# A change to a kernel

A Trainium2 kernel in raw Bass. Each change is traced through the code before it is run; then its result is given, and at the end why.

## The inputs

From the reference program:

~~~python
kernel_name = 'mk_seq_postln_d1_jaxref_r8_17b564'
~~~

The reference program's inputs, by name, type and shape:

~~~text
L0_attn_x: float32 [16, 512, 128]
L0_attn_Wz: float32 [128, 256]
L0_attn_Win: float32 [128, 648]
L0_attn_Wzg: float32 [256, 512]
L0_attn_Wout: float32 [512, 128]
L0_attn_dt_bias: float32 [8]
L0_attn_A_log: float32 [8]
L0_attn_D_param: float32 [8]
L0_ffn_P_w: float32 [64, 128]
L0_ffn_U1: float32 [12, 64]
L0_ffn_U2: float32 [12, 64]
L0_ffn_U3: float32 [12, 64]
L0_ffn_W1: float32 [12, 512, 128]
L0_ffn_W2: float32 [12, 128, 512]
L0_ffn_b2: float32 [12, 128]
~~~

## The kernel

This version passes the check below. Parts that the changes do not touch are left out, as marked.

~~~python
from contextlib import ExitStack
import numpy as np
import concourse.bass as bass
from concourse import mybir
F32 = mybir.dt.float32
F32R = mybir.dt.float32r
I32 = mybir.dt.int32
U32 = mybir.dt.uint32
ALU = mybir.AluOpType
ACT = mybir.ActivationFunctionType
AX = mybir.AxisListType
P = 128
D = 128
NB, T = 16, 512
NC = T // P
H, HD, NS = 8, 64, 64
NQ = H // 2
DI = H * HD
DZ = 2 * D
NK = DZ // P
E, TOPK = 12, 3
HID = 512
NH = HID // P
NG = E * D // T
EG = E // NG
NR = 3
WCOLS = 32
B2ROW = E * NC
LN_EPS = 1e-5
LOG_EXP = "natural_log_exp_and_others"
MIX_USES = (
# ... lines 32 to 39 left out
MIX_USE = {u[0]: n for n, u in enumerate(MIX_USES)}
NX = 2
class Batch:
    def __init__(self, reg, off):
        self.reg, self.off = reg, off
    def prev(self):
        return Batch(self.reg, self.off - 1)
# ... lines 47 to 54 left out
def layer_program(nc, x, Wz, Win, Wzg, Wout, dt_bias, A_log, D_param, P_w, U1T, U2T, U3T, W1T, W2T, b2, out):
    ctx = ExitStack()
    with ctx:
        def sb(name, shape, dt=F32):
            return ctx.enter_context(nc.sbuf_tensor(name, shape, dt))
# ... lines 60 to 70 left out
        ident = ident4[:, 0:P]
# ... lines 72 to 74 left out
        x_in = sb("x_in", [P, NC, D])
        xT = sb("xT", [P, T])
        xT_hi, xT_lo = sb("xT_hi", [P, T], F32R), sb("xT_lo", [P, T], F32R)
        BT, CT = sb("BT", [P, T]), sb("CT", [P, T])
# ... lines 79 to 81 left out
        Gh = [sb(f"Gh{n}", [P, NC, P]) for n in range(2)]
        Wt = sb("Wt", [P, 2, 2 * T])
        S, St = sb("S", [P, NC - 1, NQ * HD]), sb("St", [P, NQ * HD])
# ... lines 85 to 87 left out
        seg_b = [sb(f"seg_b{n}", [P, T]) for n in range(2)]
# ... lines 89 to 98 left out
        rows = sb("rows", [P, P])
        row_b = [sb(f"row_b{n}", [P, T]) for n in range(2)]
        dw_dram = nc.dram_tensor("dw_rows", (E, T), F32, kind="Internal").ap()
        dA_dram = nc.dram_tensor("dA_rows", (H, T), F32, kind="Internal").ap()
        cum_dram = nc.dram_tensor("cum_rows", (H, T), F32, kind="Internal").ap()
# ... lines 104 to 106 left out
        acc = sb("acc", [P, NC, D])
# ... lines 108 to 110 left out
        lg = fbuf[:, 3, 0:NC * NR * E].rearrange("p (g e) -> p g e", e=E)
# ... lines 112 to 118 left out
        xb = [ctx.enter_context(nc.psum_tensor(f"mix_bank{n}", [P, T], F32)) for n in range(NX)]
        hb = [ctx.enter_context(nc.psum_tensor(f"exp_bank{n}", [P, T], F32)) for n in range(NH)]
        rb = ctx.enter_context(nc.psum_tensor("turn_bank", [P, T], F32))
        unit = ctx.enter_context(nc.psum_tensor("unit_bank", [P, T], F32))
        prods = {}
        def product(name, n, step=1):
            prods[name] = Product(ctx.enter_context(nc.semaphore(name)), name, n, step)
        for name, n in dict(
            ps_xT=1, xT=1, xT_lo=1, ps_dtB=1, dt_raw=1, dt_v=15, dt_s=2, dt_q=1, a_split=1, ps_BC=1, BC=1,
            ps_z=NK, tanh=NK, silu=NK, silu_hi=NK, silu_lo=NK, ps_X=NC, Xd=NC, ps_zg=NQ, zg=NQ,
            ps_dA=1, dA=1, ecum=1, ps_G=1, Gm=1, ps_ends=1, ends=1, end_dt=1, Xde=NC - 1,
            ps_st=2, state=NC - 1, st_tmp=NC - 2, ctd=NQ, scan=H, G_dt=H, G_skip=H, W=H,
            ps_yq=NQ, gated=NQ, ps_out=1, v=1,
            ln1_v=7, ln1_s=2, x1=1, ps_x1T=1, x1T=1, ps_lg=1, lg=1, rt_v=8, rt_s=1, dw=1, ps_dwT=1, dwT=1,
            xw=E, xw_hi=E, xw_lo=E, ps_h=E - 1, ps_h_full=NH, gelu=NH,
            gelu_hi=NH, gelu_lo=NH // 2, gelu_lo_v=NH // 2, ps_b2=1, acc=1,
            ps_y=NC * NG, comb=NC * (E + 1), ln2_v=7, ln2_s=2, o=1,
        ).items():
            product(name, n)
        product("x_in", 1, 16)
        product("stored", 1, 16)
        product("dw_out", 1, 16)
        product("rates_out", 2, 16)
        for n in range(2):
            product(f"row_in{n}", E // 2, 16)
            product(f"seg_in{n}", H // 2, 16)
            product(f"ctd_in{n}", NQ, 16)
        sems = {n: ctx.enter_context(nc.semaphore("set_" + n)) for n in
                ("win", "wz", "wzg", "wbdt", "small", "decay_par", "ring0", "ring1", "ring2", "ring3",
                 "late0", "late1", "late2", "late3", "late4", "b2_in", "w_hi", "w_lo0", "w_lo1",
                 "ident", "masks", "cast", "chain", "alog", "neg_a", "ps_r", "router", "pad", "zero")}
        waited = {}
        def wait(eng, name, b, k=None):
            p = prods[name]
            v = b.off * p.n * p.step + (p.n if k is None else k) * p.step
            seen = waited.setdefault(id(eng), {})
            if (b.reg is None and v <= 0) or seen.get(name, -10**9) >= v:
                return
            seen[name] = v
            eng.wait_ge(p.sem, v if b.reg is None else b.reg * (p.n * p.step) + v)
            if eng is SP:
                alone(SP)
        def alone(eng):
            eng.nop(nofuse=True)
        def sig(name, ins):
            p = prods[name]
            p.done += 1
            ins.then_inc(p.sem, p.step)
        def link(eng, name, b, ins, count):
            count[0] += 1
            sig(name, ins)
            wait(eng, name, b, count[0])
        def mm3(ps, pairs, start=True, stop=True, before=lambda j: None):
            last = None
            n = len(pairs)
            for j, (s_hi, s_lo, m_hi, m_lo) in enumerate(pairs):
                before(j)
                nc.tensor.matmul(ps, s_hi, m_hi, start=start and j == 0, stop=False)
                nc.tensor.matmul(ps, s_hi, m_lo, start=False, stop=False)
                last = nc.tensor.matmul(ps, s_lo, m_hi, start=False, stop=stop and j == n - 1)
            return last
        def mix_bank(b, use):
            n = MIX_USE[use]
            if n >= NX:
                before, owner = n - NX, b
            else:
                before, owner = max(m for m in range(len(MIX_USES)) if m % NX == n), b.prev()
            name, reader, k = MIX_USES[before]
            wait(nc.tensor, reader, owner.prev() if name == "dwT" else owner, k)
            return xb[n % NX]
        def bank_of(use):
            return xb[MIX_USE[use] % NX]
        tok = lambda c: slice(c * P, (c + 1) * P)
        PE, DVE, AC, PO, SP = nc.tensor, nc.vector, nc.scalar, nc.gpsimd, nc.sync
        NCAST = 7
        mix_stage = Xd[:, :, :].rearrange("p c n -> p (c n)")
        st_win, st_wz = mix_stage[:, 0:648], mix_stage[:, 648:904]
        st_wzg = mix_stage[:, 904:904 + NK * DI].rearrange("p (k n) -> p k n", k=NK)
        def round_rest(n, src, hi, lo, scale=None):
            if scale is None:
                DVE.tensor_copy(hi, src).then_inc(sems["chain"], 1)
            DVE.wait_ge(sems["chain"], n)
            if scale is None:
                DVE.tensor_tensor(lo, src, hi.bitcast(F32), ALU.subtract).then_inc(sems["cast"], 1)
            else:
                DVE.scalar_tensor_tensor(lo, src, scale, hi.bitcast(F32), ALU.mult, ALU.subtract).then_inc(sems["cast"], 1)
        def setup(eng):
            if eng is SP:
                SP.dma_start(x_in[:, :, :], x[0].rearrange("(c p) d -> p c d", p=P)).then_inc(prods["x_in"].sem, 16)
                SP.dma_start(st_win, Win[:, :]).then_inc(sems["win"], 16)
                SP.dma_start(st_wz, Wz[:, :]).then_inc(sems["wz"], 16)
# ... lines 210 to 220 left out
            if eng is PO:
                PO.memset(ident4[:, :], 0.0).then_inc(sems["ident"], 1)
                PO.wait_ge(sems["ident"], 1)
                PO.affine_select(out=ident4[:, :], in_=ident4[:, :], compare_op=ALU.not_equal, fill=1.0, base=0,
                                 pattern=[[0, NC], [-1, P]], channel_multiplier=1).then_inc(sems["ident"], 1)
                PO.memset(wbdt[:, :], 0.0).then_inc(sems["pad"], 1)
                PO.memset(ut, 0.0).then_inc(sems["pad"], 1)
                PO.memset(b2_sb[:, :], 0.0).then_inc(sems["pad"], 1)
                PO.memset(rows[:, :], 0.0).then_inc(sems["pad"], 1)
                PO.memset(BT[:, :], 0.0).then_inc(sems["pad"], 1)
                PO.memset(cum_t[:, :], 0.0).then_inc(sems["pad"], 1)
# ... lines 232 to 246 left out
            if eng is PE:
                PE.wait_ge(sems["ident"], 2)
            if eng is AC:
                AC.wait_ge(sems["pad"], 6)
        def setup_z(eng):
# ... lines 252 to 255 left out
            if eng is PE:
                PE.wait_ge(sems["cast"], 1)
                PE.wait_ge(sems["wbdt"], 2)
        def setup_zg(eng):
            if eng is AC:
                AC.wait_ge(sems["wzg"], 16)
                AC.activation(wzg_hi[:, :, :], st_wzg, ACT.Copy, scale=0.5).then_inc(sems["chain"], 1)
            if eng is DVE:
                DVE.wait_ge(sems["masks"], 6)
                DVE.wait_ge(sems["ident"], 2)
                DVE.tensor_copy(strict_r[:, :], strict).then_inc(sems["cast"], 1)
                DVE.tensor_copy(iota_e[:, :], iota_i[:, :]).then_inc(sems["cast"], 1)
                DVE.tensor_copy(unit[:, :], ident4[:, :]).then_inc(sems["cast"], 1)
                round_rest(4, st_wzg, wzg_hi[:, :, :], wzg_lo[:, :, :], 0.5)
                DVE.wait_ge(sems["cast"], NCAST)
                DVE.wait_ge(sems["decay_par"], 48)
            if eng is PE:
                PE.wait_ge(sems["cast"], NCAST)
        NW, RING, LATE = 2 * E, 4, 5
        N1 = 14
        late_stage = [acc[:, :, :].rearrange("p c d -> p (c d)"), Gh[0][:, :, :].rearrange("p c t -> p (c t)"),
                      Gh[1][:, :, :].rearrange("p c t -> p (c t)"), seg_b[0][:, :], seg_b[1][:, :]]
        def w_tile(k):
            if k < E:
                return W1T[:, k, :], w1_hi[:, k, :], w1_lo[:, k, :]
            kc, g = divmod(k - E, NG)
            cols = slice(g * T, (g + 1) * T)
            return W2T[kc * P:(kc + 1) * P, cols], w2_hi[:, kc, cols], w2_lo[:, kc, cols]
        def w_stage(k):
            if k < N1:
                return fbuf[:, k % RING, :], sems[f"ring{k % RING}"], 16 * (k // RING + 1)
            return late_stage[(k - N1) % LATE], sems[f"late{(k - N1) % LATE}"], 16 * ((k - N1) // LATE + 1)
        def on_dve(k):
            return k < N1 and k % 2 == 1
        def rests(k):
            return (k + 1) // 2 if on_dve(k) else (k // 2 + 1 if k < N1 else k - N1 // 2 + 1)
        def load_w(eng, ks):
            for k in ks:
                at, landed, n = w_stage(k)
                if eng is SP:
                    old = k - RING if k < N1 else k - LATE
                    if old >= (0 if k < N1 else N1):
                        SP.wait_ge(sems["w_hi"], old + 1)
                        SP.wait_ge(sems["w_lo1" if on_dve(old) else "w_lo0"], rests(old))
                        SP.wait_ge(landed, n - 16)
                    SP.dma_start(at, w_tile(k)[0]).then_inc(landed, 16)
        def split_w(eng, ks):
            for k in ks:
                _, hi, lo = w_tile(k)
                at, landed, n = w_stage(k)
                if eng is AC:
                    AC.wait_ge(landed, n)
                    AC.copy(hi, at).then_inc(sems["w_hi"], 1)
                if eng is (DVE if on_dve(k) else PO):
                    eng.wait_ge(sems["w_hi"], k + 1)
                    eng.tensor_tensor(lo, at, hi.bitcast(F32), ALU.subtract).then_inc(sems["w_lo1" if on_dve(k) else "w_lo0"], 1)
                if k + RING < N1:
                    load_w(eng, [k + RING])
        def load_b2(eng):
            if eng is SP:
                for c in range(NC):
                    SP.dma_start(b2_sb[B2ROW + c:B2ROW + E * NC:NC, c, :], b2[:, :]).then_inc(sems["b2_in"], 16)
        def late_free(eng):
            if eng is SP:
                wait(SP, "W", Batch(None, 0))
                wait(SP, "scan", Batch(None, 0))
        def late_over(eng):
            if eng is SP:
                SP.wait_ge(sems["w_lo0"], rests(NW - 1))
        def first_weights_ready(eng):
            if eng in (PE, DVE, AC):
                eng.wait_ge(sems["w_lo0"], rests(N1 - 2))
                eng.wait_ge(sems["w_lo1"], rests(N1 - 1))
                eng.wait_ge(sems["w_hi"], N1)
        def second_weights_ready(eng):
            if eng is PE:
                PE.wait_ge(sems["b2_in"], 16 * NC)
            if eng in (PE, AC, DVE):
                eng.wait_ge(sems["w_lo0"], rests(NW - 1))
        def neg_a_ready(eng):
            if eng is AC:
                AC.wait_ge(sems["decay_par"], 48)
# ... lines 338 to 342 left out
                PO.wait_ge(sems["neg_a"], 1)
        def router_product(eng):
            if eng is PE:
                PE.wait_ge(sems["small"], 16 * 5)
                PE.wait_ge(sems["pad"], 6)
                PE.matmul(rb[:, 0:NR * E], pw, ut[:, 0:NR * E], start=True, stop=True).then_inc(sems["ps_r"], 1)
            if eng is DVE:
                DVE.wait_ge(sems["ps_r"], 1)
                DVE.tensor_copy(router[:, :], rb[:, 0:NR * E]).then_inc(sems["router"], 1)
        def mix_x(eng, b):
            if eng is PE:
                wait(PE, "x_in", b)
                ps = mix_bank(b, "xT")
                for c in range(NC):
                    last = PE.transpose(ps[:, tok(c)], x_in[:, c, :], ident[:, :])
                sig("ps_xT", last)
            if eng is AC:
                wait(AC, "ps_xT", b)
                wait(AC, "ps_yq", b.prev())
                AC.copy(xT_hi[:, :], bank_of("xT")[:, :])
                sig("xT", AC.copy(xT[:, :], bank_of("xT")[:, :]))
            if eng is DVE:
                wait(DVE, "xT", b)
                wait(DVE, "ps_yq", b.prev())
                sig("xT_lo", DVE.tensor_tensor(xT_lo[:, :], xT[:, :], xT_hi[:, :].bitcast(F32), ALU.subtract))
        def mix_dt(eng, b):
            if eng is PE:
                wait(PE, "xT", b)
                ps = mix_bank(b, "dtB")
                for c in range(NC):
                    last = PE.matmul(ps[:, c * P:c * P + NS + H], xT[:, tok(c)], wbdt[:, :], start=True, stop=True)
                sig("ps_dtB", last)
            ps = bank_of("dtB")[:, :].rearrange("p (c n) -> p c n", c=NC)
            e, u, den, one, m, q = (dt_s[:, n, :] for n in range(6))
            flat = delta[:, :, :].rearrange("p c h -> p (c h)")
            if eng is AC:
                wait(AC, "ps_dtB", b)
                wait(AC, "ps_st", b.prev())
                AC.copy(B_tok[:, :, :], ps[:, :, 0:NS])
                wait(AC, "G_dt", b.prev())
                sig("dt_raw", AC.copy(delta[:, :, :], ps[:, :, NS:NS + H]))
        def mix_step(eng, b):
# ... lines 385 to 395 left out
            if eng is PO:
# ... lines 397 to 423 left out
                sig("a_split", PO.tensor_tensor(a_lo[:, :, :], a, a_hi[:, :, :].bitcast(F32), ALU.subtract))
        def mix_bc(eng, b):
            if eng is PE:
                wait(PE, "xT_lo", b)
                ps = mix_bank(b, "BC")
                sig("ps_BC", mm3(ps[:, :], [(wbc_hi[:, :], wbc_lo[:, :], xT_hi[:, :], xT_lo[:, :])]))
            if eng is AC:
                wait(AC, "ps_BC", b)
                wait(AC, "ps_G", b.prev())
                wait(AC, "ctd", b.prev())
                AC.copy(BT[0:NS, :], bank_of("BC")[0:NS, :])
                AC.copy(CT[0:NS, :], bank_of("BC")[NS:2 * NS, :])
                sig("BC", AC.copy(CT[NS:2 * NS, :], bank_of("BC")[NS:2 * NS, :]))
        def mix_load_next(eng, b):
            if eng is SP:
                wait(SP, "ps_xT", b)
                wait(SP, "x1", b)
                sig("x_in", SP.dma_start(x_in[:, :, :], x_rows(Batch(b.reg, b.off + 1))))
        def x_rows(b):
            return x[b.index()].rearrange("(c p) d -> p c d", p=P) if b.reg is None else \
                x[bass.ds(b.index(), 1), :, :].rearrange("o (c p) d -> p (o c) d", p=P)
        def out_rows(b):
            return out[b.index()].rearrange("(c p) d -> p c d", p=P) if b.reg is None else \
                out[bass.ds(b.index(), 1), :, :].rearrange("o (c p) d -> p (o c) d", p=P)
        def mix_z(eng, b):
            for k in range(NK):
                if eng is PE:
                    wait(PE, "xT_lo", b)
                    ps = mix_bank(b, f"z{k}")
                    w = slice(k * P, (k + 1) * P)
                    sig("ps_z", mm3(ps[:, :], [(wz_hi[:, w], wz_lo[:, w], xT_hi[:, :], xT_lo[:, :])]))
                if eng is AC:
                    wait(AC, "ps_z", b, k + 1)
                    wait(AC, "ps_yq", b.prev())
                    sig("tanh", AC.activation(silu[:, k, :], bank_of(f"z{k}")[:, :], ACT.Tanh, scale=0.5))
                if eng is DVE:
                    wait(DVE, "tanh", b, k + 1)
                    sig("silu", DVE.scalar_tensor_tensor(silu[:, k, :], silu[:, k, :], 1.0, bank_of(f"z{k}")[:, :],
                                                         ALU.add, ALU.mult))
        def mix_silu_split(eng, b):
            for k in range(NK):
                if eng is AC:
                    wait(AC, "silu", b, k + 1)
                    wait(AC, "ps_y", b.prev().prev())
                    sig("silu_hi", AC.copy(sp_hi[:, k, :], silu[:, k, :]))
                if eng is PO:
                    wait(PO, "silu_hi", b, k + 1)
                    sig("silu_lo", PO.tensor_tensor(sp_lo[:, k, :], silu[:, k, :], sp_hi[:, k, :].bitcast(F32),
                                                    ALU.subtract))
        def mix_X(eng, b, cs):
            for c in cs:
                if eng is PE:
                    ps = mix_bank(b, f"X{c}")
                    sig("ps_X", mm3(ps[:, :], [(xT_hi[:, tok(c)], xT_lo[:, tok(c)], wx_hi[:, :], wx_lo[:, :])]))
                if eng is DVE:
                    wait(DVE, "ps_X", b, c + 1)
                    wait(DVE, "ps_yq", b.prev())
                    sig("Xd", DVE.tensor_copy(Xd[:, c, :], bank_of(f"X{c}")[:, :]))
        def mix_zg(eng, b):
            for q in range(NQ):
                if eng is PE:
                    wait(PE, "silu_lo", b)
                    ps = mix_bank(b, f"zg{q}")
                    w = slice(q * P, (q + 1) * P)
                    sig("ps_zg", mm3(ps[:, :], [(wzg_hi[:, k, w], wzg_lo[:, k, w], sp_hi[:, k, :], sp_lo[:, k, :])
                                                for k in range(NK)]))
                if eng is AC:
                    wait(AC, "ps_zg", b, q + 1)
                    wait(AC, "ps_out", b.prev())
                    sig("zg", AC.copy(zg[:, q, :], bank_of(f"zg{q}")[:, :]))
        R1 = slice(0, H * NC)
        def mix_rates(eng, b):
            if eng is PE:
                wait(PE, "a_split", b)
                ps = mix_bank(b, "rates")
                sig("ps_dA", PE.transpose(ps[R1, 0:P], a_rows[:, :, :].rearrange("p h c -> p (h c)"), ident[:, :]))
            if eng is AC:
                wait(AC, "ps_ends", b)
                wait(AC, "ecum", b.prev())
                wait(AC, "rates_out", b.prev())
                sig("dA", AC.activation(dA_t[R1, :], bank_of("rates")[R1, 0:P], ACT.Exp))
            if eng is DVE:
                wait(DVE, "dA", b)
                wait(DVE, "rates_out", b.prev())
                sig("ecum", DVE.tensor_tensor_scan(cum_t[R1, :], dA_t[R1, :], upper[R1, P - 1:P].to_broadcast([H * NC, P]),
                                                   1.0, ALU.mult, ALU.mult))
            if eng is SP:
                wait(SP, "dA", b)
                wait(SP, "scan", b.prev())
                sig("rates_out", SP.dma_start(dA_dram.rearrange("h (c t) -> (h c) t", t=P)[:, 1:P], dA_t[R1, 1:P]))
                wait(SP, "ecum", b)
                wait(SP, "ctd", b.prev())
                sig("rates_out", SP.dma_start(cum_dram.rearrange("h (c t) -> (h c) t", t=P), cum_t[R1, :]))
                wait(SP, "rates_out", b)
                seg_row(b, 0)
                seg_row(b, 1)
                start_row(b, 0)
                start_row(b, 1)
        def seg_row(b, h):
            sig(f"seg_in{h % 2}", SP.dma_start(seg_b[h % 2][:, :], dA_dram[h].partition_broadcast(P)))
        def start_row(b, q):
            wait(SP, "ps_yq", b if q >= 2 else b.prev(), q - 1 if q >= 2 else None)
            for j in range(2):
                sig(f"ctd_in{q % 2}", SP.dma_start(ctd[j * NS:(j + 1) * NS, q % 2, :],
                                                   cum_dram[2 * q + j, P:T].partition_broadcast(NS)))
        def mix_scores(eng, b):
            if eng is PE:
                wait(PE, "BC", b)
                ps = mix_bank(b, "G")
                for c in range(NC):
                    last = PE.matmul(ps[:, tok(c)], BT[:, tok(c)], CT[:, tok(c)], start=True, stop=True)
                sig("ps_G", last)
            if eng is AC:
                wait(AC, "ps_G", b)
                wait(AC, "G_dt", b.prev())
                sig("Gm", AC.copy(Gm[:, :, :].rearrange("p c t -> p (c t)"), bank_of("G")[:, :]))
        def mix_ends(eng, b):
            if eng is PE:
                wait(PE, "a_split", b)
# ... lines 543 to 570 left out
        def mix_states(eng, b):
            N = NQ * HD
            place = (("st01", 0, 1), ("st01", N, 1), ("st2", 0, 2))
            if eng is PE:
                for c, (use, at, _) in enumerate(place):
                    if c != 1:
                        wait(PE, "Xde", b, 2 if c == 0 else 3)
                        ps = mix_bank(b, use)
                    xv = Xde[:, c, :].rearrange("p (q j n) -> p j q n", j=2, n=HD)
                    for j in range(2):
                        last = PE.matmul(ps[j * NS:(j + 1) * NS, at:at + N].rearrange("p (q n) -> p q n", n=HD),
                                         B_tok[:, c, :], xv[:, j], start=True, stop=True)
                    if c > 0:
                        sig("ps_st", last)
            if eng is DVE:
                for c, (use, at, k) in enumerate(place):
                    ps = bank_of(use)[:, at:at + N]
                    wait(DVE, "ps_st", b, k)
                    wait(DVE, "ps_yq", b.prev())
                    if c == 0:
                        sig("state", DVE.tensor_copy(S[:, 0, :], ps))
                    else:
                        wait(DVE, "state", b, c)
                        sig("st_tmp", DVE.tensor_tensor(
                            St[:, :].rearrange("p (q n) -> p q n", n=HD), S[:, c - 1, :].rearrange("p (q n) -> p q n", n=HD),
                            total[:, c * NQ:(c + 1) * NQ].unsqueeze(2).to_broadcast([P, NQ, HD]), ALU.mult))
                        wait(DVE, "st_tmp", b, c)
                        sig("state", DVE.tensor_tensor(S[:, c, :], St[:, :], ps, ALU.add))
        def mix_score_step(eng, b, h):
            G = Gh[h % 2]
            if eng is AC:
                wait(AC, "Gm", b)
                if h >= 2:
                    wait(AC, "W", b, h - 1)
                else:
                    wait(AC, "W", b.prev())
                for c in range(NC):
                    last = AC.activation(G[:, c, :], Gm[:, c, :], ACT.Copy, scale=delta[:, c, h:h + 1])
                sig("G_dt", last)
        def mix_score_skip(eng, b, h):
            G = Gh[h % 2]
            if eng is DVE:
                wait(DVE, "G_dt", b, h + 1)
                flat = G[:, :, :].rearrange("p c t -> p (c t)")
                sig("G_skip", DVE.scalar_tensor_tensor(flat, unit[:, :], d_b[:, h:h + 1], flat, ALU.mult, ALU.add))
        def mix_decay(eng, b, h):
            q, j = divmod(h, 2)
            W = Wt[:, q % 2, j * T:(j + 1) * T]
            if eng is DVE:
                wait(DVE, f"seg_in{h % 2}", b, h // 2 + 1)
                wait(DVE, "ps_st", b)
                if q >= 2:
                    wait(DVE, "ps_yq", b, q - 1)
                sig("scan", DVE.tensor_tensor_scan(W, seg_b[h % 2][:, :], unit[:, :], 0.0, ALU.mult, ALU.add))
            if eng is SP and h + 2 < H:
                wait(SP, "scan", b, h + 1)
                seg_row(b, h + 2)
            if eng is PO:
                wait(PO, "scan", b, h + 1)
                wait(PO, "G_skip", b, h + 1)
                sig("W", PO.tensor_tensor(W, W, Gh[h % 2][:, :, :].rearrange("p c t -> p (c t)"), ALU.mult))
# ... lines 632 to 686 left out
        def norm_root(eng, b, pre):
            veps, lnv, r0 = (nrm[:, k, :] for k in range(3))
            if eng is AC:
                wait(AC, pre + "_v", b, 3)
                sig(pre + "_s", AC.activation(lnv, veps, ACT.Ln))
                wait(AC, pre + "_s", b, 1)
                sig(pre + "_s", AC.activation(r0, lnv, ACT.Exp, scale=-0.5))
# ... lines 694 to 701 left out
                link(DVE, pre + "_v", b, DVE.tensor_scalar(t0, t1, -0.5, 1.5, ALU.mult, ALU.add), n)
                link(DVE, pre + "_v", b, DVE.tensor_tensor(rstd, r0, t0, ALU.mult), n)
                before_write()
                for c in range(NC):
                    last = DVE.tensor_scalar(dst[:, c, :], src[:, c, :], mv[:, c, 0:1], rstd[:, c:c + 1],
                                             ALU.subtract, ALU.mult)
                sig(done, last)
                wait(DVE, done, b)
        def route_norm(eng, b):
            if eng is DVE:
                wait(DVE, "v", b)
            norm_stats(eng, b, "ln1", x_in)
            if eng is AC:
                AC.preload_act_table_set(LOG_EXP)
            norm_root(eng, b, "ln1")
            norm_apply(eng, b, "ln1", x_in, x1, "x1", lambda: wait(DVE, "acc", b.prev()))
        def route_transpose(eng, b):
            if eng is PE:
                wait(PE, "x1", b)
                wait(PE, "acc", b.prev())
                for c in range(NC):
                    last = PE.transpose(rb[:, tok(c)], x1[:, c, :], ident[:, :])
                sig("ps_x1T", last)
            if eng is AC:
                wait(AC, "ps_x1T", b)
                wait(AC, "ps_lg", b.prev())
                sig("x1T", AC.copy(x1T, rb[:, :]))
        def route_logits(eng, b):
            if eng is PE:
                wait(PE, "x1T", b)
                ps = mix_bank(b, "lg")
                for c in range(NC):
                    last = PE.matmul(ps[:, c * P:c * P + NR * E], x1T[:, tok(c)], router[:, :], start=True, stop=True)
                sig("ps_lg", last)
            if eng is AC:
                wait(AC, "ps_lg", b)
                wait(AC, "gelu_hi", b.prev())
                wait(AC, "gelu_lo", b.prev())
                wait(AC, "gelu_lo_v", b.prev())
                sig("lg", AC.copy(lg[:, :, :].rearrange("p (c r) e -> p c (r e)", c=NC),
                                  bank_of("lg")[:, :].rearrange("p (c n) -> p c n", c=NC)[:, :, 0:NR * E]))
        def route_weights(eng, b):
            NGR = NC * NR
            wide3 = [P, NGR, E]
            if eng is DVE:
                n = [0]
                wait(DVE, "lg", b)
                wait(DVE, "gelu_lo", b.prev())
                alone(DVE)
                for g in range(NGR):
                    last = DVE.max(mx[:, g, :], lg[:, g, :])
                link(DVE, "rt_v", b, last, n)
                alone(DVE)
                for g in range(NGR):
                    last = DVE.max_index(ix[:, g, :], mx[:, g, :], lg[:, g, :])
                link(DVE, "rt_v", b, last, n)
                link(DVE, "rt_v", b, DVE.tensor_tensor(lg[:, :, :], lg[:, :, :], mx[:, :, 0:1].to_broadcast(wide3),
                                                       ALU.subtract), n)
                for k in range(TOPK):
                    last = DVE.tensor_tensor(hot[:, k, :, :], iota_e[:, :].unsqueeze(1).to_broadcast(wide3),
                                             ix[:, :, k:k + 1].to_broadcast(wide3), ALU.is_equal)
                link(DVE, "rt_v", b, last, n)
                link(DVE, "rt_v", b, DVE.tensor_tensor(hot[:, 0], hot[:, 0], hot[:, 1], ALU.add), n)
                link(DVE, "rt_v", b, DVE.tensor_tensor(hot[:, 0], hot[:, 0], hot[:, 2], ALU.add), n)
                wait(DVE, "rt_s", b)
                link(DVE, "rt_v", b, DVE.tensor_tensor(lg[:, :, :], lg[:, :, :], hot[:, 0], ALU.mult), n)
                link(DVE, "rt_v", b, DVE.tensor_reduce(ssum[:, :], lg[:, :, :], AX.X, ALU.add), n)
                wait(DVE, "ps_dwT", b.prev())
                sig("dw", DVE.reciprocal(srec[:, :], ssum[:, :]))
                wait(DVE, "dw", b)
                lv = lg[:, :, :].rearrange("p (c r) e -> p c r e", c=NC)
                rv = srec[:, :].rearrange("p (c r) -> p c r", c=NC)
                cols = dwpad[:, :, :].rearrange("p e c -> p c e")
                for r, dst in ((0, cols[:, :, 0:E]), (1, dw2_new[:, :, :]), (2, cols[:, :, E:2 * E])):
                    last = DVE.tensor_tensor(dst, lv[:, :, r, :], rv[:, :, r:r + 1].to_broadcast([P, NC, E]), ALU.mult)
                sig("dwr", last)
            if eng is AC:
                wait(AC, "rt_v", b, 3)
                sig("rt_s", AC.activation(lg[:, :, :], lg[:, :, :], ACT.Exp))
        def route_rows(eng, b):
            if eng is PE:
                wait(PE, "lg", b)
                wait(PE, "dwr", b)
                alone(PE)
                ps = mix_bank(Batch(b.reg, b.off + 1), "dwT")
                alone(PE)
                sig("ps_dwT", PE.transpose(ps[:, 0:P], dwpad[:, :, :].rearrange("p e c -> p (e c)"), ident[:, :]))
            if eng is AC:
                wait(AC, "ps_dwT", b)
                wait(AC, "ps_b2", b.prev())
                wait(AC, "dw_out", b.prev())
                sig("dwT", AC.copy(rows[:, :], bank_of("dwT")[:, 0:P]))
            if eng is SP:
                wait(SP, "dwT", b)
                wait(SP, "xw", b.prev())
                sig("dw_out", SP.dma_start(dw_dram.rearrange("e (c t) -> (e c) t", t=P), rows[0:E * NC, :]))
                wait(SP, "dw_out", b)
                expert_weight(b, 0)
                expert_weight(b, 1)
        def expert_weight(b, e):
            sig(f"row_in{e % 2}", SP.dma_start(row_b[e % 2][:, :], dw_dram[e].partition_broadcast(P)))
        def expert_prep(eng, b, e):
            expert_row(eng, b, e)
            expert_split(eng, b, e)
        def expert_row(eng, b, e):
            if eng is DVE:
# ... lines 808 to 812 left out
                sig("xw", DVE.tensor_tensor(wide[e % 2], rb[:, :], row_b[e % 2][:, :], ALU.mult))
            if eng is SP and e + 2 < E:
                wait(SP, "xw", b, e + 1)
                expert_weight(b, e + 2)
        def expert_split(eng, b, e):
            at = (e + 2) % NH
            if eng is AC:
                wait(AC, "xw", b, e + 1)
                wait(AC, "ps_y", b.prev())
                if e >= 4:
                    wait(AC, "ps_h", b, e - 3)
                elif e >= 2 and (b.reg is not None or b.off < NB - 1):
                    wait(AC, "ps_zg", Batch(b.reg, b.off + 1))
                sig("xw_hi", AC.copy(sp_hi[:, at, :], wide[e % 2]))
            if eng is PO:
                wait(PO, "xw_hi", b, e + 1)
                sig("xw_lo", PO.tensor_tensor(sp_lo[:, at, :], wide[e % 2], sp_hi[:, at, :].bitcast(F32), ALU.subtract))
        def expert_in(eng, b, e):
            if eng is PE:
                at = (e + 2) % NH
                if e == 0:
                    wait(PE, "comb", b.prev())
                wait(PE, "xw_lo", b, e + 1)
                for hc in range(NH):
                    w = slice(hc * P, (hc + 1) * P)
                    last = mm3(hb[hc][:, :], [(w1_hi[:, e, w], w1_lo[:, e, w], sp_hi[:, at, :], sp_lo[:, at, :])],
                               start=(e == 0), stop=(e == E - 1))
                    if e == E - 1:
                        sig("ps_h_full", last)
                if e < E - 1:
                    sig("ps_h", last)
# ... lines 844 to 866 left out
        def expert_b2(eng, b):
            if eng is PE:
                wait(PE, "dwT", b)
                wait(PE, "xw", b)
                sig("ps_b2", PE.matmul(rb[:, :], rows[:, :], b2_sb[:, :, :].rearrange("p c d -> p (c d)"), start=True, stop=True))
            if eng is DVE:
# ... lines 873 to 875 left out
                sig("acc", DVE.tensor_tensor(acc[:, :, :], rb[:, :].rearrange("p (c d) -> p c d", c=NC), x1, ALU.add))
                wait(DVE, "acc", b)
        def expert_out(eng, b, c, gs=range(NG)):
            per = E + 1
# ... lines 880 to 905 left out
            if eng is DVE and NG - 1 in gs:
                wait(DVE, "comb", b, (c + 1) * per - 1)
                sig("comb", DVE.tensor_tensor(acc[:, c, :], acc[:, c, :], acc_odd[:, :], ALU.add))
                wait(DVE, "comb", b, (c + 1) * per)
        def expert_norm_stats(eng, b):
            if eng is DVE:
                wait(DVE, "comb", b)
            norm_stats(eng, b, "ln2", acc)
        def expert_norm(eng, b):
            norm_apply(eng, b, "ln2", acc, acc, "o", lambda: None)
            store(eng, b)
        def store(eng, b):
            if eng is SP:
                wait(SP, "o", b)
                sig("stored", SP.dma_start(out_rows(b), acc[:, :, :]))
        def experts(eng, b, es, ahead):
            for e in es:
                while ahead[0] <= min(e + 2, E - 1):
                    expert_prep(eng, b, ahead[0])
                    ahead[0] += 1
                expert_in(eng, b, e)
        def body(eng, b, front_next, norm_before=True):
            p, nxt = b.prev(), Batch(b.reg, b.off + 1)
            ahead = [4]
            expert_split(eng, p, 0)
            mix_scores(eng, b)
            mix_silu_split(eng, b)
            mix_rates(eng, b)
            mix_ends(eng, b)
            expert_prep(eng, p, 1)
            expert_in(eng, p, 0)
            mix_X(eng, b, [2])
            if norm_before:
                expert_norm_stats(eng, p.prev())
            mix_zg(eng, b)
            mix_X(eng, b, [3])
            if norm_before:
                norm_root(eng, p.prev(), "ln2")
            expert_prep(eng, p, 2)
            expert_in(eng, p, 1)
            expert_prep(eng, p, 3)
            mix_states(eng, b)
            mix_score_step(eng, b, 0)
            experts(eng, p, [2], ahead)
            mix_score_skip(eng, b, 0)
            mix_decay(eng, b, 0)
            mix_score_step(eng, b, 1)
            e = 3
            for q in range(NQ):
                mix_from_start(eng, b, q)
                experts(eng, p, [e], ahead)
                mix_score_skip(eng, b, 2 * q + 1)
                mix_decay(eng, b, 2 * q + 1)
                if q < NQ - 1:
                    mix_score_step(eng, b, 2 * q + 2)
                if q > 0:
                    mix_y(eng, b, q - 1)
                experts(eng, p, [e + 1], ahead)
                if q == NQ - 1 and norm_before:
                    expert_norm(eng, p.prev())
                e += 2
                if q < NQ - 1:
                    mix_score_skip(eng, b, 2 * q + 2)
                    mix_decay(eng, b, 2 * q + 2)
                    mix_score_step(eng, b, 2 * q + 3)
            experts(eng, p, range(e, E), ahead)
            mix_y(eng, b, NQ - 1)
# ... lines 973 to 990 left out
            if front_next:
                mix_bc(eng, nxt)
                mix_dt(eng, nxt)
            expert_out(eng, p, 3, range(0, 1))
            if front_next:
                mix_z(eng, nxt)
                mix_step(eng, nxt)
            expert_out(eng, p, 3, range(1, NG - 1))
            expert_row(eng, b, 0)
            if front_next:
                mix_X(eng, nxt, [0, 1])
            expert_out(eng, p, 3, range(NG - 1, NG))
        def mixer_alone(eng, b):
            mix_x(eng, b)
            setup_z(eng)
            neg_a_ready(eng)
            mix_bc(eng, b)
            mix_dt(eng, b)
            if eng is PE:
                PE.wait_ge(sems["cast"], 3)
            mix_z(eng, b)
            mix_step(eng, b)
            setup_zg(eng)
            mix_silu_split(eng, b)
            mix_X(eng, b, range(2))
            mix_scores(eng, b)
            if eng is PE:
                PE.wait_ge(sems["masks"], 6)
                PE.wait_ge(sems["cast"], NCAST)
            if eng in (SP, DVE):
                eng.wait_ge(sems["zero"], 16)
            mix_rates(eng, b)
            mix_ends(eng, b)
            mix_X(eng, b, [2])
            split_w(eng, range(0, 4))
            mix_zg(eng, b)
            mix_X(eng, b, [3])
            router_product(eng)
            split_w(eng, range(4, 8))
            mix_states(eng, b)
            mix_score_step(eng, b, 0)
            mix_score_skip(eng, b, 0)
            mix_decay(eng, b, 0)
            mix_score_step(eng, b, 1)
            k = 8
            for q in range(NQ):
                mix_from_start(eng, b, q)
                mix_score_skip(eng, b, 2 * q + 1)
                mix_decay(eng, b, 2 * q + 1)
                if q < NQ - 1:
                    mix_score_step(eng, b, 2 * q + 2)
                    split_w(eng, range(k, k + 2))
                    k += 2
                    mix_score_skip(eng, b, 2 * q + 2)
                    mix_decay(eng, b, 2 * q + 2)
                    mix_score_step(eng, b, 2 * q + 3)
                mix_y(eng, b, q)
            load_w(eng, [N1])
            late_free(eng)
            load_w(eng, range(N1 + 1, N1 + LATE))
            load_b2(eng)
            mix_out(eng, b)
            if eng is PE:
                PE.wait_ge(sems["router"], 1)
            first_weights_ready(eng)
            route_norm(eng, b)
            mix_load_next(eng, b)
            split_w(eng, range(N1, N1 + LATE))
            route_transpose(eng, b)
            route_logits(eng, b)
            load_w(eng, range(N1 + LATE, NW))
            split_w(eng, range(N1 + LATE, NW))
            nxt = Batch(None, 1)
            mix_x(eng, nxt)
            route_weights(eng, b)
            route_rows(eng, b)
            mix_bc(eng, nxt)
            mix_dt(eng, nxt)
            mix_z(eng, nxt)
            mix_step(eng, nxt)
            expert_row(eng, b, 0)
            mix_X(eng, nxt, [0, 1])
        def mixture_alone(eng, b):
            ahead = [4]
            expert_split(eng, b, 0)
            expert_prep(eng, b, 1)
            expert_in(eng, b, 0)
            expert_prep(eng, b, 2)
            expert_in(eng, b, 1)
            expert_prep(eng, b, 3)
            experts(eng, b, [2, 3], ahead)
# ... lines 1082 to 1097 left out
        def program(eng):
# ... lines 1099 to 1108 left out
            if eng is SP:
                wait(SP, "stored", Batch(None, NB - 1))
        product("dwr", 1)
        block = ctx.enter_context(nc.Block())
# ... lines 1113 to 1130 left out
def kernel(L0_attn_x, L0_attn_Wz, L0_attn_Win, L0_attn_Wzg, L0_attn_Wout, L0_attn_dt_bias, L0_attn_A_log,
# ... lines 1132 to 1145 left out
    aps = [nc.dram_tensor("in_" + k, v.shape, mybir.dt.from_np(v.dtype), kind="ExternalInput").ap() for k, v in arrays.items()]
    res = nc.dram_tensor("result", (NB, T, D), F32, kind="ExternalOutput").ap()
# ... lines 1148 to 1151 left out
~~~

## The check

Each version is built for the chip and then run in the instruction-level simulator with its race detector on. The run must end, and the outputs must be finite and agree with the reference within bounds. A version can fail by a data race, a semaphore race, a deadlock, NaN or inf, wrong values, a read of memory that it has not written, or a refusal by the build. The simulator fills memory that was never written with NaN and refuses most reads of bytes that still belong to an earlier tile.

## Change 1, to the kernel above

~~~diff
--- before.py
+++ after.py
@@ -145,7 +145,7 @@
             product(f"ctd_in{n}", NQ, 16)
         sems = {n: ctx.enter_context(nc.semaphore("set_" + n)) for n in
                 ("win", "wz", "wzg", "wbdt", "small", "decay_par", "ring0", "ring1", "ring2", "ring3",
-                 "late0", "late1", "late2", "late3", "late4", "b2_in", "w_hi", "w_lo0", "w_lo1",
+                 "late0", "late1", "late2", "late3", "b2_in", "x_first", "w_hi", "w_lo0", "w_lo1",
                  "ident", "masks", "cast", "chain", "alog", "neg_a", "ps_r", "router", "pad", "zero")}
         waited = {}
         def wait(eng, name, b, k=None):
@@ -184,8 +184,14 @@
             else:
                 before, owner = max(m for m in range(len(MIX_USES)) if m % NX == n), b.prev()
             name, reader, k = MIX_USES[before]
-            wait(nc.tensor, reader, owner.prev() if name == "dwT" else owner, k)
+            if name == "dwT":
+                owner = owner.prev()
+                if owner.reg is None and owner.off == 0:
+                    name, reader, k = MIX_USES[MIX_USE["lg"] - NX]
+            wait(nc.tensor, reader, owner, k)
             return xb[n % NX]
+        def first(b):
+            return b.reg is None and b.off == 0
         def bank_of(use):
             return xb[MIX_USE[use] % NX]
         tok = lambda c: slice(c * P, (c + 1) * P)
@@ -269,11 +275,9 @@
                 round_rest(4, st_wzg, wzg_hi[:, :, :], wzg_lo[:, :, :], 0.5)
                 DVE.wait_ge(sems["cast"], NCAST)
                 DVE.wait_ge(sems["decay_par"], 48)
-            if eng is PE:
-                PE.wait_ge(sems["cast"], NCAST)
-        NW, RING, LATE = 2 * E, 4, 5
-        N1 = 14
-        late_stage = [acc[:, :, :].rearrange("p c d -> p (c d)"), Gh[0][:, :, :].rearrange("p c t -> p (c t)"),
+        NW, RING, LATE = 2 * E, 4, 4
+        N1, NV = 16, 8
+        late_stage = [Gh[0][:, :, :].rearrange("p c t -> p (c t)"),
                       Gh[1][:, :, :].rearrange("p c t -> p (c t)"), seg_b[0][:, :], seg_b[1][:, :]]
         def w_tile(k):
             if k < E:
@@ -286,9 +290,9 @@
                 return fbuf[:, k % RING, :], sems[f"ring{k % RING}"], 16 * (k // RING + 1)
             return late_stage[(k - N1) % LATE], sems[f"late{(k - N1) % LATE}"], 16 * ((k - N1) // LATE + 1)
         def on_dve(k):
-            return k < N1 and k % 2 == 1
+            return k < NV and k % 2 == 1
         def rests(k):
-            return (k + 1) // 2 if on_dve(k) else (k // 2 + 1 if k < N1 else k - N1 // 2 + 1)
+            return (k + 1) // 2 if on_dve(k) else (k // 2 + 1 if k < NV else k - NV // 2 + 1)
         def load_w(eng, ks):
             for k in ks:
                 at, landed, n = w_stage(k)
@@ -324,8 +328,8 @@
                 SP.wait_ge(sems["w_lo0"], rests(NW - 1))
         def first_weights_ready(eng):
             if eng in (PE, DVE, AC):
-                eng.wait_ge(sems["w_lo0"], rests(N1 - 2))
-                eng.wait_ge(sems["w_lo1"], rests(N1 - 1))
+                eng.wait_ge(sems["w_lo0"], rests(N1 - 1))
+                eng.wait_ge(sems["w_lo1"], rests(NV - 1))
                 eng.wait_ge(sems["w_hi"], N1)
         def second_weights_ready(eng):
             if eng is PE:
@@ -349,12 +353,16 @@
             if eng is DVE:
                 DVE.wait_ge(sems["ps_r"], 1)
                 DVE.tensor_copy(router[:, :], rb[:, 0:NR * E]).then_inc(sems["router"], 1)
-        def mix_x(eng, b):
-            if eng is PE:
-                wait(PE, "x_in", b)
+        def mix_x(eng, b, early=False):
+            if eng is PE:
+                if early:
+                    PE.wait_ge(sems["x_first"], 16)
+                else:
+                    wait(PE, "x_in", b)
+                xs = acc if early else x_in
                 ps = mix_bank(b, "xT")
                 for c in range(NC):
-                    last = PE.transpose(ps[:, tok(c)], x_in[:, c, :], ident[:, :])
+                    last = PE.transpose(ps[:, tok(c)], xs[:, c, :], ident[:, :])
                 sig("ps_xT", last)
             if eng is AC:
                 wait(AC, "ps_xT", b)
@@ -708,12 +716,16 @@
                 sig(done, last)
                 wait(DVE, done, b)
         def route_norm(eng, b):
+            route_stats(eng, b)
+            route_scale(eng, b)
+        def route_stats(eng, b):
             if eng is DVE:
                 wait(DVE, "v", b)
             norm_stats(eng, b, "ln1", x_in)
             if eng is AC:
                 AC.preload_act_table_set(LOG_EXP)
             norm_root(eng, b, "ln1")
+        def route_scale(eng, b):
             norm_apply(eng, b, "ln1", x_in, x1, "x1", lambda: wait(DVE, "acc", b.prev()))
         def route_transpose(eng, b):
             if eng is PE:
@@ -729,7 +741,7 @@
         def route_logits(eng, b):
             if eng is PE:
                 wait(PE, "x1T", b)
-                ps = mix_bank(b, "lg")
+                ps = hb[0] if first(b) else mix_bank(b, "lg")
                 for c in range(NC):
                     last = PE.matmul(ps[:, c * P:c * P + NR * E], x1T[:, tok(c)], router[:, :], start=True, stop=True)
                 sig("ps_lg", last)
@@ -739,7 +751,7 @@
                 wait(AC, "gelu_lo", b.prev())
                 wait(AC, "gelu_lo_v", b.prev())
                 sig("lg", AC.copy(lg[:, :, :].rearrange("p (c r) e -> p c (r e)", c=NC),
-                                  bank_of("lg")[:, :].rearrange("p (c n) -> p c n", c=NC)[:, :, 0:NR * E]))
+                                  (hb[0] if first(b) else bank_of("lg"))[:, :].rearrange("p (c n) -> p c n", c=NC)[:, :, 0:NR * E]))
         def route_weights(eng, b):
             NGR = NC * NR
             wide3 = [P, NGR, E]
@@ -783,14 +795,14 @@
                 wait(PE, "lg", b)
                 wait(PE, "dwr", b)
                 alone(PE)
-                ps = mix_bank(Batch(b.reg, b.off + 1), "dwT")
+                ps = hb[1] if first(b) else mix_bank(Batch(b.reg, b.off + 1), "dwT")
                 alone(PE)
                 sig("ps_dwT", PE.transpose(ps[:, 0:P], dwpad[:, :, :].rearrange("p e c -> p (e c)"), ident[:, :]))
             if eng is AC:
                 wait(AC, "ps_dwT", b)
                 wait(AC, "ps_b2", b.prev())
                 wait(AC, "dw_out", b.prev())
-                sig("dwT", AC.copy(rows[:, :], bank_of("dwT")[:, 0:P]))
+                sig("dwT", AC.copy(rows[:, :], (hb[1] if first(b) else bank_of("dwT"))[:, 0:P]))
             if eng is SP:
                 wait(SP, "dwT", b)
                 wait(SP, "xw", b.prev())
@@ -927,24 +939,28 @@
         def body(eng, b, front_next, norm_before=True):
             p, nxt = b.prev(), Batch(b.reg, b.off + 1)
             ahead = [4]
-            expert_split(eng, p, 0)
-            mix_scores(eng, b)
-            mix_silu_split(eng, b)
-            mix_rates(eng, b)
-            mix_ends(eng, b)
+            if norm_before:
+                expert_split(eng, p, 0)
+                mix_scores(eng, b)
+                mix_silu_split(eng, b)
+                mix_rates(eng, b)
+                mix_ends(eng, b)
+            elif eng is PE:
+                wait(PE, "lg", p)
+                wait(PE, "dwT", p)
             expert_prep(eng, p, 1)
             expert_in(eng, p, 0)
-            mix_X(eng, b, [2])
             if norm_before:
+                mix_X(eng, b, [2])
                 expert_norm_stats(eng, p.prev())
-            mix_zg(eng, b)
-            mix_X(eng, b, [3])
-            if norm_before:
+                mix_zg(eng, b)
+                mix_X(eng, b, [3])
                 norm_root(eng, p.prev(), "ln2")
             expert_prep(eng, p, 2)
             expert_in(eng, p, 1)
             expert_prep(eng, p, 3)
-            mix_states(eng, b)
+            if norm_before:
+                mix_states(eng, b)
             mix_score_step(eng, b, 0)
             experts(eng, p, [2], ahead)
             mix_score_skip(eng, b, 0)
@@ -1009,11 +1025,12 @@
             if eng is PE:
                 PE.wait_ge(sems["cast"], 3)
             mix_z(eng, b)
+            setup_zg(eng)
             mix_step(eng, b)
-            setup_zg(eng)
             mix_silu_split(eng, b)
             mix_X(eng, b, range(2))
             mix_scores(eng, b)
+            split_w(eng, range(0, 2))
             if eng is PE:
                 PE.wait_ge(sems["masks"], 6)
                 PE.wait_ge(sems["cast"], NCAST)
@@ -1022,16 +1039,17 @@
             mix_rates(eng, b)
             mix_ends(eng, b)
             mix_X(eng, b, [2])
-            split_w(eng, range(0, 4))
+            split_w(eng, range(2, 4))
             mix_zg(eng, b)
             mix_X(eng, b, [3])
             router_product(eng)
-            split_w(eng, range(4, 8))
+            mix_score_step(eng, b, 0)
+            mix_score_step(eng, b, 1)
             mix_states(eng, b)
-            mix_score_step(eng, b, 0)
             mix_score_skip(eng, b, 0)
             mix_decay(eng, b, 0)
-            mix_score_step(eng, b, 1)
+            split_w(eng, range(4, 8))
+            nxt = Batch(None, 1)
             k = 8
             for q in range(NQ):
                 mix_from_start(eng, b, q)
@@ -1044,32 +1062,50 @@
                     mix_score_skip(eng, b, 2 * q + 2)
                     mix_decay(eng, b, 2 * q + 2)
                     mix_score_step(eng, b, 2 * q + 3)
+                else:
+                    split_w(eng, range(k, N1))
                 mix_y(eng, b, q)
-            load_w(eng, [N1])
+            if eng is SP:
+                SP.dma_start(acc[:, :, :], x_rows(nxt)).then_inc(sems["x_first"], 16)
             late_free(eng)
-            load_w(eng, range(N1 + 1, N1 + LATE))
+            load_w(eng, range(N1, N1 + LATE))
             load_b2(eng)
             mix_out(eng, b)
             if eng is PE:
                 PE.wait_ge(sems["router"], 1)
             first_weights_ready(eng)
-            route_norm(eng, b)
+            if eng is not DVE:
+                mix_x(eng, nxt, True)
+            route_stats(eng, b)
+            if eng is DVE:
+                mix_x(eng, nxt, True)
+            mix_bc(eng, nxt)
+            mix_dt(eng, nxt)
+            route_scale(eng, b)
             mix_load_next(eng, b)
-            split_w(eng, range(N1, N1 + LATE))
             route_transpose(eng, b)
             route_logits(eng, b)
+            split_w(eng, range(N1, N1 + LATE))
             load_w(eng, range(N1 + LATE, NW))
-            split_w(eng, range(N1 + LATE, NW))
-            nxt = Batch(None, 1)
-            mix_x(eng, nxt)
+            if eng is not DVE:
+                mix_z(eng, nxt)
             route_weights(eng, b)
             route_rows(eng, b)
-            mix_bc(eng, nxt)
-            mix_dt(eng, nxt)
-            mix_z(eng, nxt)
+            if eng is DVE:
+                mix_z(eng, nxt)
             mix_step(eng, nxt)
+            mix_silu_split(eng, nxt)
+            mix_X(eng, nxt, [0, 1])
+            mix_scores(eng, nxt)
+            mix_rates(eng, nxt)
+            mix_ends(eng, nxt)
+            mix_X(eng, nxt, [2])
             expert_row(eng, b, 0)
-            mix_X(eng, nxt, [0, 1])
+            expert_split(eng, b, 0)
+            mix_zg(eng, nxt)
+            mix_X(eng, nxt, [3])
+            split_w(eng, range(N1 + LATE, NW))
+            mix_states(eng, nxt)
         def mixture_alone(eng, b):
             ahead = [4]
             expert_split(eng, b, 0)
~~~

### Trace

1. The hunks in order:
   - `sems` drops `late4` and adds `x_first`.
   - `mix_bank` takes another predecessor in place of `dwT` when the owner is batch 0.
   - `setup_zg` loses its PE wait.
   - `LATE` becomes 4, `N1` 16 and `NV` 8; `acc` leaves `late_stage`.
   - `on_dve`, `rests` and `first_weights_ready` follow.
   - `mix_x` may read `acc`.
   - `route_norm` is split in two.
   - Batch 0's `lg` and `dwT` move to `hb[0]` and `hb[1]`.
   - `body` skips much of its front when `norm_before` is false.
   - `mixer_alone` is reordered and runs batch 1's `mix_rates`, `mix_ends`, `mix_zg` and `mix_states` itself.

2. Weight counts. `on_dve` holds for k=1,3,5,7, with rests 1..4. On Pool, k=0,2,4,6 give 1..4, k=8 gives 8-4+1=5, k=15 gives 12 and k=23 gives 20. `first_weights_ready` waits `w_lo0>=12`, `w_lo1>=4`, `w_hi>=16`: exactly tiles 0..15. The splits cover 0-1, 2-3, 4-7, 8-13 (q=0,1,2) and 14-15 (q=3). Ring loads reach k+4=15 at k=11. The counts agree.

3. Does removing PE's `cast` wait expose `wzg_lo`, `strict_r` or `unit`? PE still has `PE.wait_ge(sems["cast"], NCAST)` before `mix_rates`, and `mix_zg` follows it. `mix_X` and `mix_scores` run before it, behind `cast>=3`; of the seven casts, `setup_zg` makes four, so 3 covers every earlier one. On Activation the moved `setup_zg` still follows `mix_z`. Closed on the printed lines.

4. Batch 0's `lg` in `hb[0]` and `dwT` in `hb[1]`: could `expert_in(p, 0)` overwrite them before Activation reads them? `body` adds `wait(PE, "lg", p)` and `wait(PE, "dwT", p)` before `expert_in` when `norm_before` is false. `lg`'s four matmuls each use `start=True` without accumulation and `dwT` is one transpose, so the cleared bits in that bank, as the Trainium skill's PSUM page describes them, do no harm. The replacement wait `MIX_USES[MIX_USE["lg"] - NX]` depends on lines 32 to 39, left out. It is consistent if `lg` shares `dwT`'s bank.

5. Early `xT` from `acc`. SP issues `acc <- x_rows(nxt)` with `x_first` +16, and PE waits 16 before its transposes. `acc` is no longer a weight stage, so no weight load meets it. DVE's later `acc` write follows `ps_b2`, which follows the transposes on PE. One side effect: batch 1 no longer passes `wait(PE, "x_in", b)`, which had ordered the `x_in` load before later readers by way of `ps_xT`. Whether batch 1's reader in `mix_out` has its own `x_in` wait is left out, so this stays open.

6. Engine order around the new front. PE issues xT, BC, dtB, x1T, lg, z0, z1 and then the `dwT` transpose into `hb[1]`. DVE runs `route_stats`, `mix_x`, `mix_bc` (nothing there), `route_scale`, `route_weights` and then `mix_z`. Activation's `norm_root` needs only DVE's statistics, which DVE issues before its `mix_x`. Activation's tanh needs z0 and z1, and PE's `dwr` needs DVE's route only. No cycle shows in these lines.

7. Late stages. `late_stage` is now Gh0, Gh1, seg_b0, seg_b1. With k-16 modulo 4: k=16 and 20 use Gh0, 17 and 21 Gh1, 18 and 22 `seg_b[0]`, 19 and 23 `seg_b[1]`. The first four loads sit behind `late_free`. For k=22, `old`=18: SP waits `w_hi>=19`, `w_lo0>=15`, `late2>=16`, then issues the load that brings `late2` to 32. For k=23 the waits are `w_hi>=20`, `w_lo0>=16`, `late3>=16`. These are sound among themselves.

8. Who else touches `seg_b` while tiles 22 and 23 are staged? SP's order in `mixer_alone` is: `load_w(eng, range(N1 + LATE, NW))`, then `route_rows`, then `mix_rates(eng, nxt)`. The last ends with `wait(SP, "rates_out", b)`, `seg_row(b, 0)`, `seg_row(b, 1)`. `seg_row` is one line: `SP.dma_start(seg_b[h % 2][:, :], dA_dram[h].partition_broadcast(P))`. For batch 1 this writes `seg_b[0]` and `seg_b[1]`, the bytes of tiles 22 and 23.

9. Does some wait place that write after the tiles are consumed? In `mix_rates` SP waits `dA` of batch 1, `scan` of batch 0, `ecum` of batch 1, `ctd` of batch 0 and `rates_out`. None involves `w_hi`, `w_lo0`, `late2` or `late3`. Indirectly, `dA` comes from Activation's `Exp`, which stands before `split_w(eng, range(N1 + LATE, NW))` on that engine. That split comes after `mix_zg` and `mix_X [3]` of batch 1. So program order points the wrong way: the seg rows may be issued before tiles 22 and 23 are split.

10. `late_over`, whose body is `SP.wait_ge(sems["w_lo0"], rests(NW - 1))`, is the guard for this hand-over. It is not called inside `mixer_alone`, which is printed whole; a call in `program` would come before or after all of `mixer_alone`, and could not stand between its load and its `mix_rates`. In the old order batch 1's `mix_rates` ran in `body`, after `mixer_alone` had ended, so such a call could protect it.

11. The result on memory: the load of tile 22 and `seg_row(nxt, 0)` are two DMA writes to `seg_b[0]` with no wait for the reads of tile 22 between them. The Trainium skill's DMA page says DMAs are not ordered by sharing an engine or queue and that the completion semaphore is the ordering available. Activation's `AC.copy(hi, at)` and Pool's subtract then read `seg_b[0]` after `late2>=32`, with nothing ordering them against the seg row's write. Tile 23 in `seg_b[1]` meets the same fate. W2 would also be split from decay rates, so values would suffer too.

12. Gh for batch 1: `mix_score_step` stays in `body`. Its protection depends on left-out lines, so it is not used in the verdict.

13. Weighing: the unordered accesses of steps 8 to 11 occur on every schedule, in straight-line code before any output is compared. Wrong W2 values would be met later, at the comparison. The `x_in` question in step 5 is only possible. No earlier deadlock or build refusal was found. The forecast is a data race on `seg_b`, between batch 1's seg rows and the last late weight tiles.

Verdict before the run: it fails with a data race (chance of passing: 5 in 100).

### Result

The version failed with a data race.

~~~text
RaceCondition: Single-core race (core 0)
READ(seg_b0) without proper synchronization with prior op WRITE(seg_b0) that updates seg_in0 to 80, but this READ only waited on seg_in0 >= 64. The prior op is SDMA packets on HWDGE queue of SP (qSPDynamicHW) engines 0,1,2,3,4,5,6,7,8,9,10,11,12,13,14,15 (#66 on engine 0).
Prior Instruction I-210 :  SP DMACopy out=[dt.float32@seg_b0_set:[[512, 128], [1, 512]]] in=[dt.float32@dA_rows_set:[[0, 128], [1, 512]]] queue=qSPDynamicHW mode=Copy oob_is_err=True cce_op=AluOpType.bypass single_packet=False ant_dge_precooked=True  update:S[seg_in0]+=16
Current Instruction I-4710 : ACT TensorCopy wait:S[set_late2]>=32 out=[dt.float32r@w2_hi_set+5120:[[6144, 128], [1, 512]]] in=[dt.float32@seg_b0_set:[[512, 128], [1, 512]]]  update:S[set_w_hi]++1
~~~

## Trying a fix

Steps 8 to 11 hold for the read of tile 22: I-210 is batch 1's `seg_row`, raising `seg_in0` to 80; I-4710 copies tile 22 after `set_late2` reaches 32. SP needs `late_over` before batch 1's `mix_rates`. Step 5's `x_in` wait, likely missing too, returns to PE in `body`.

~~~diff
--- before.py
+++ after.py
@@ -947,4 +947,5 @@
                 mix_ends(eng, b)
             elif eng is PE:
+                wait(PE, "x_in", b)
                 wait(PE, "lg", p)
                 wait(PE, "dwT", p)
@@ -1098,4 +1099,5 @@
             mix_X(eng, nxt, [0, 1])
             mix_scores(eng, nxt)
+            late_over(eng)
             mix_rates(eng, nxt)
             mix_ends(eng, nxt)
~~~

`w_lo0` at 20 means Pool has finished every rest, each after its `w_hi` count, so both seg rows follow all reads of tiles 22 and 23. All late loads and the first expert rows are issued before this wait, so no printed wait of the splits depends on later SP work. The PE wait targets a load already issued. Left-out `mix_ends`, `mix_out` or `program` lines may still hide a bank wait or another race. Chance of passing: 66 in 100.

The patched version passed the check.

The run confirms that both added waits together let the check pass; it ran in the simulator, not on a chip. The seg-row race is cured, with more order than needed: `late_over` also holds both `rates_out` stores and expert row 2 behind the splits. A wait just before `seg_row(b, 0)` would leave the stores free. "Pool has finished every rest" is false: DVE makes those of tiles 1, 3, 5 and 7. The `x_in` wait guessed at left-out lines; no run tested it alone.

## Why change 1 failed

The rule is in the code: the rows' writes need a wait that covers the last reads of the weights staged in the same buffers. The DMA page adds that a completion semaphore is what orders DMAs. Before the change all of Activation's splits preceded batch 1's `Exp` on that engine, and `dA` gates the seg rows. All of Pool's splits preceded batch 1's `a_split` on Pool, which PE waits for in `mix_rates` and again at the head of `mix_ends`; `Exp` waits for `ps_ends`, whose signal is in a left-out line, most likely on PE after that wait. The change puts the splits of tiles 20 to 23 after `Exp` on Activation and after `a_split` on Pool, so neither chain covers them any longer. A chip could therefore split decay rates into W2 (not run).

The trace in hindsight. The forecast was right. Step 9 decided it, and steps 8 and 10 hold too. Step 6 says that PE's `dwr` needs "DVE's route only", which is too narrow: DVE's `route_weights` also waits `rt_s`, Activation's `Exp`, which follows Activation's tanh. PE issues z0 and z1 before it waits for `dwr`, so still no cycle arises. Step 8 says that `mix_rates` ends with the two seg rows, but two `start_row` calls follow them, which does not matter here.

The result settles steps 8 to 11 for the read of tile 22. Tile 23 on `seg_b[1]` and the two DMA writes of step 11 were not reported, and were not run separately. Step 4 rested on the left-out `MIX_USES` and step 12 on other left-out lines; the patched version leaves both arrangements as they are and passes. Step 5 stays open: the patched version adds PE's `x_in` wait, so its pass does not show whether `mix_out` has one of its own.

To carry over. When a later batch's front is moved ahead of a staged weight split, list every buffer that this front fills by DMA, and check that the issuing queue waits, directly or through a chain of other waits, for the last read of each tile staged there.
